# A change to a kernel

A Trainium2 kernel in raw Bass. Each change is traced through the code before it is run; then its result is given, and at the end why.

## The reference

~~~python
import numpy as np
import jax
import jax.numpy as jnp
def _softmax(x, axis=-1):
    return jax.nn.softmax(x, axis=axis)
def _gelu(x):
    return jax.nn.gelu(x, approximate=True)
def _silu(x):
    return jax.nn.silu(x)
def _sigmoid(x):
    return jax.nn.sigmoid(x)
def _layernorm(x, axis=-1, eps=1e-5):
    m = jnp.mean(x, axis=axis, keepdims=True)
    v = jnp.var(x, axis=axis, keepdims=True)
    return (x - m) / jnp.sqrt(v + eps)
def _scatter_add(tgt, idx, src, axis=0):
    return tgt.at[idx].add(src)
def _segment_sum(src, seg, n):
    return jax.ops.segment_sum(src, seg, n)
kernel_name = 'mk_adj_preln_d1_adj_256_915fe2'
def setup_inputs(seed: int = 0):
    np.random.seed(seed)
    _w = jnp.asarray
    def _rec_inputs():
        import jax
        import jax.numpy as jnp
        _gk = jax.random.key(seed)
        x = -0.0005207 + 1.001 * jax.random.normal(jax.random.fold_in(_gk, 1), (8192, 256), jnp.float32)
        _w = (1.0 + jnp.arange(8192, dtype=jnp.float32)) ** -0.5
        _w = _w / _w.mean()
        _pij = jnp.clip(0.00195312 * _w[:, None] * _w[None, :], 0.0, 1.0)
        _a = jax.random.uniform(jax.random.fold_in(_gk, 2), (8192, 8192)) < _pij
        adj = _a.astype(jnp.int32)
        return x, adj
    x, adj = _rec_inputs()
    def _L0_gnn_setup():
        import jax, jax.numpy as jnp
        import numpy as np
        N, D = (8192, 256)
        NEG_BIG = -9000000000000000.0
        key = jax.random.key(seed)
        k1, k2, k3 = jax.random.split(key, 3)
        h = jax.random.normal(k1, (N, D), dtype=jnp.float32)
        adj = jax.random.randint(k2, (N, N), 0, 2, dtype=jnp.int32)
        bound = np.sqrt(6.0 / (2 * D + 1)).astype(np.float32)
        a = jax.random.uniform(k3, (2 * D, 1), dtype=jnp.float32, minval=-bound, maxval=bound)
        return {'h': h, 'adj': adj, 'a': a}
    _L0_gnn_all = _L0_gnn_setup()
    _L0_gnn_in = {k: v for k, v in _L0_gnn_all.items() if k in ('a', )}
    del _L0_gnn_all
    return {
        "x": x,
        "adj": adj,
        "L0_gnn_a": _L0_gnn_in["a"],
    }
def reference(x, adj, L0_gnn_a):
    import jax
    import jax.numpy as jnp
    def _L0_gnn_ref(h, adj, a):
        import jax, jax.numpy as jnp
        import numpy as np
        N, D = (8192, 256)
        NEG_BIG = -9000000000000000.0
        d = h.shape[1]
        h1 = h @ a[:d]
        h2 = h @ a[d:]
        e = jax.nn.leaky_relu(h1 + h2.T, negative_slope=0.01)
        attention = jnp.where(adj > 0, e, NEG_BIG)
        attention = jax.nn.softmax(attention, axis=1)
        return attention @ h
    h = jnp.maximum(_layernorm(x, axis=-1), 0.0)
    x = x + _L0_gnn_ref(h, adj, L0_gnn_a)
    return x
_drawn_inputs = setup_inputs
def setup_inputs(seed=0):
    import zlib
    import numpy as np
    out = dict(_drawn_inputs(seed))
    spreads = {}
    factors = {}
    for name, (base, spread) in spreads.items():
        noise = np.random.default_rng([zlib.crc32(name.encode()), seed]).standard_normal(out[name].shape)
        drawn = base * np.exp(spread * noise) if base else spread * noise
        out[name] = jnp.asarray(drawn.astype(out[name].dtype))
    for name, factor in factors.items():
        out[name] = (out[name] * factor).astype(out[name].dtype)
    return out
~~~

## The kernel

This version passes the check below.

~~~python
import concourse.bass as bass
from concourse import mybir
from contextlib import ExitStack
def masked_graph_attention(nc, x, adj, a, out):
    f32, f32r, i32, i8 = mybir.dt.float32, mybir.dt.float32r, mybir.dt.int32, mybir.dt.int8
    f8 = mybir.dt.float8e5
    ALU = mybir.AluOpType
    ACT = mybir.ActivationFunctionType
    ds = bass.ds
    P = 128
    N, D = x.shape
    G = 4
    BLK = P * G
    NB = N // BLK
    NI = NB // 2
    NT = N // P
    CI, PI = 2, 4
    CB, PB = CI * NI, PI * NI
    NTOT = NB * NI
    PAIR = 2 * BLK
    WC = D + 2
    HL, LL = 4, 2
    PS = 320
    ENDING = {0: [0, 1], 1: [2], 2: [3], 3: []}
    EPS = 1e-5
    SLOPE = 0.01
    HEADROOM = 35.0
    x_v = x.rearrange("(c p e) d -> c p (e d)", p=P, e=G)
    x_w = x.rearrange("(c p e) d -> c p e d", p=P, e=G)
    out_v = out.rearrange("(c p e) d -> c p (e d)", p=P, e=G)
    adj_v = adj.rearrange("(b p t) j -> b p t j", p=P, t=G)
    a_row = a.rearrange("k o -> o k")
    ctx = ExitStack()
    with ctx:
        def sb(name, shape, dt):
            return ctx.enter_context(nc.sbuf_tensor(name, shape, dt))
        def pb(name, shape, dt):
            return ctx.enter_context(nc.psum_tensor(name, shape, dt))
        def sem(name):
            return ctx.enter_context(nc.semaphore(name))
        h_hi = sb("h_hi", [P, NT, WC], f32r)
        h_lo = sb("h_lo", [P, NT, WC], f32r)
        adj_in = sb("adj_in", [P, CI, G, BLK], i32)
        mask8 = sb("mask8", [P, CI, G, BLK], f8)
        mask_words = mask8[:, :, :, :].rearrange("p c t j -> p (c t j)").bitcast(f32).rearrange(
            "p (c t w) -> p c t w", c=CI, t=G)
        E = sb("E", [P, 2, PAIR], f32)
        W = sb("W", [P, 2, PAIR], f32)
        w_hi = sb("w_hi", [P, HL, PAIR], f32r)
        w_lo = sb("w_lo", [P, LL, PAIR], f32r)
        r_rep = sb("r_rep", [P, 2, BLK], f32)
        ident = sb("ident", [P, P], f32)
        ones = sb("ones", [P, P], f32)
        a_rep = r_rep[:, 1, 0:2 * D]
        xb = sb("xb", [P, G, D], f32)
        hb = sb("hb", [P, G, D], f32)
        x_bufs = {1: W[:, 0, :].rearrange("p (e d) -> p e d", e=G)}
        h_bufs = {1: E[:, 1, :].rearrange("p (e d) -> p e d", e=G)}
        hmean, hshare = hb[:, 0, :], hb[:, 1, :]
        rb_later = hb[:, 2:4, :].rearrange("p a (u i) -> p (a u) i", i=P)
        rb_first = W[:, 1, 0:BLK].rearrange("p (t i) -> p t i", t=G)
        stage = sb("stage", [P, G, WC], f32)
        r_all = sb("r_all", [P, NT], f32)
        q_all = sb("q_all", [P, NT], f32)
        bst = sb("bst", [P, G, 6], f32)
        mv = sb("mv", [P, G, 2], f32)
        rstd = sb("rstd", [P, G], f32)
        nmean = sb("nmean", [P, G], f32)
        shift = sb("shift", [P, G], f32)
        zeros = sb("zeros", [P, G], f32)
        mhalf = sb("mhalf", [P, G], f32)
        h12 = sb("h12", [P, 2, G], f32)
        anorm = sb("anorm", [P, 2], f32)
        nshift = sb("nshift", [P, 2], f32)
        nsum = sb("nsum", [P, 1], f32)
        floor = sb("floor", [P, 1], f32)
        eps = sb("eps", [P, G], f32)
        d_now = sb("d_now", [P, G], f32)
        half = sb("half", [P, 2], f32)
        zrow = sb("zrow", [P, G], f32)
        den = sb("den", [P, G], f32)
        rinv = sb("rinv", [P, G], f32)
        acc = pb("acc", [P, G, 512], f32)
        T = pb("T", [P, CI, BLK], f32)
        T8 = T[:, :, :].rearrange("p c w -> p (c w)").bitcast(i8).rearrange("p (c i e) -> p c e i", c=CI, e=G)
        rep = pb("rep", [P, BLK], f32)
        hs_ps = pb("hs_ps", [P, 512], f32)
        junk = rep[:, :].rearrange("p (u d) -> p u d", u=2)
        s_a = sem("a_loaded")
        s_adj = [sem(f"adj_loaded{i}") for i in range(CI)]
        s_x = sem("x_loaded")
        s_x1 = sem("x1_loaded")
        s_const = sem("constants_ready")
        s_pool = sem("pool_step")
        s_mask = sem("mask_ready")
        s_gate = sem("convert_gate")
        s_vgate = sem("aggregate_gate")
        s_T = sem("mask_transposed")
        s_e = sem("e_ready")
        s_w = sem("w_ready")
        s_hi = sem("hi_ready")
        s_lo = sem("lo_ready")
        s_lop = sem("lo_pool_ready")
        s_used = sem("pair_used")
        s_acc = sem("acc_done")
        s_free = sem("acc_evacuated")
        s_den = sem("den_step")
        s_rinv = sem("rinv_ready")
        s_fin = sem("finish_step")
        s_y = sem("rows_normalised")
        s_o = sem("out_ready")
        s_stored = sem("x_buffer_free")
        s_rb = sem("rb_ready")
        s_rep = sem("rep_ready")
        s_rr = sem("r_rep_ready")
        s_bn = sem("bn_done")
        s_st = sem("stats_ready")
        s_rs = sem("rstd_ready")
        s_z = sem("normed")
        s_dot = sem("row_sums_done")
        s_ex = sem("exps_ready")
        s_hsum = sem("h_summed")
        s_hh = sem("h_hi_ready")
        s_hl = sem("h_lo_ready")
        s_ns = sem("nshift_ready")
        s_fl = sem("floor_ready")
        s_hs = sem("hsum_ready")
        block = ctx.enter_context(nc.Block())
        def run(eng, iteration):
            def one(b, first_block, last_block):
                iteration(b, 0, first_block, last_block, True, False)
                with eng.Fori(1, NI - 1) as it:
                    iteration(b, it, first_block, last_block, False, False)
                iteration(b, NI - 1, first_block, last_block, False, True)
            one(0, True, False)
            with eng.Fori(1, NB - 1) as b:
                one(b, False, False)
            one(NB - 1, False, True)
        @block.sync
        def _(sp):
            def load_x(c):
                if isinstance(c, int):
                    if c >= 2:
                        sp.wait_ge(s_z, 1 if c == 2 else c)
                    sp.dma_start(x_bufs.get(c, xb[:, :, :]), x_w[c]).then_inc(s_x1 if c == 1 else s_x, 16)
                else:
                    sp.wait_ge(s_z, c)
                    sp.dma_start(xb[:, :, :], x_w[c]).then_inc(s_x, 16)
            def load_adj(b, it, kc, wait):
                n = b * NI + it
                if wait:
                    sp.wait_ge(s_mask, n * CI + kc - 1)
                sp.dma_start(adj_in[:, kc, :, :], adj_v[b, :, :, ds((it * CI + kc) * BLK, BLK)]).then_inc(
                    s_adj[kc], 16)
            def iteration(b, it, first_block, last_block, first, last):
                for kc in range(CI):
                    if first_block:
                        c = it * CI + kc
                        load_x(c)
                        if first and kc == 0:
                            sp.dma_start(a_rep, a_row.partition_broadcast(P)).then_inc(s_a, 16)
                    load_adj(b, it, kc, not (first_block and first))
                if last and first_block:
                    sp.wait_ge(s_z, NB)
                    sp.sem_inc(s_stored, 16)
            run(sp, iteration)
            sp.wait_ge(s_stored, 16 * (NB + 1))
        @block.gpsimd
        def _(pool):
            nc.gpsimd.memset(ident[:], 0.0).then_inc(s_pool, 1)
            nc.gpsimd.memset(ones[:], 1.0)
            nc.gpsimd.memset(mhalf[:], -0.5)
            nc.gpsimd.memset(half[:], 0.5)
            nc.gpsimd.memset(eps[:], EPS)
            nc.gpsimd.memset(zeros[:], 0.0)
            nc.gpsimd.memset(h_hi[:, :, D + 1:WC].bitcast(f32), 0.0)
            nc.gpsimd.memset(h_lo[:, :, D + 1:WC].bitcast(f32), 0.0)
            pool.wait_ge(s_pool, 1)
            nc.gpsimd.affine_select(out=ident[:], in_=ident[:], compare_op=ALU.not_equal, fill=1.0, base=0,
                                    pattern=[[-1, P]], channel_multiplier=1).then_inc(s_const, 1)
            pool.wait_ge(s_const, 1)
            pool.wait_ge(s_dot, 2)
            nc.gpsimd.tensor_tensor(nshift[:], anorm[:], half[:], ALU.pow).then_inc(s_pool, 1)
            pool.wait_ge(s_pool, 2)
            nc.gpsimd.tensor_scalar(anorm[:], nshift[:], -(1.0 - SLOPE) * float(D) ** 0.5, HEADROOM,
                                    ALU.mult, ALU.add).then_inc(s_pool, 1)
            pool.wait_ge(s_pool, 3)
            nc.gpsimd.tensor_scalar(nshift[:], anorm[:], 0.0, None, ALU.min).then_inc(s_pool, 1)
            pool.wait_ge(s_pool, 4)
            nc.gpsimd.tensor_tensor(nsum[:], nshift[:, 0:1], nshift[:, 1:2], ALU.add).then_inc(s_ns, 1)
            def norm(c):
                pool.wait_ge(s_st, c + 1)
                if not isinstance(c, int) or c > 0:
                    pool.wait_ge(s_z, c)
                nc.gpsimd.tensor_tensor(rstd[:], mv[:, :, 1], eps[:], ALU.add).then_inc(s_pool, 1)
                nc.gpsimd.tensor_tensor(nmean[:], zeros[:], mv[:, :, 0], ALU.subtract)
                pool.wait_ge(s_pool, 2 * c + 5)
                nc.gpsimd.tensor_tensor(rstd[:], rstd[:], mhalf[:], ALU.pow).then_inc(s_pool, 1)
                pool.wait_ge(s_pool, 2 * c + 6)
                nc.gpsimd.tensor_tensor(shift[:], nmean[:], rstd[:], ALU.mult).then_inc(s_rs, 1)
            def spread_r(b):
                if isinstance(b, int) and b == 0:
                    pool.wait_ge(s_ex, 1)
                else:
                    if isinstance(b, int) and b == 1:
                        pool.wait_ge(s_hl, NB)
                        pool.wait_ge(s_hsum, NB)
                    pool.wait_ge(s_rep, b)
                pool.wait_ge(s_const, 1)
                rb = rb_first if isinstance(b, int) and b == 0 else rb_later
                nc.gpsimd.tensor_copy(rb, r_all[:, ds(G * b, G)].unsqueeze(2).to_broadcast([P, G, P])
                                      ).then_inc(s_rb, 1)
            def subtract(g, k, early):
                pool.wait_ge(s_hi, g + 1)
                if not early:
                    pool.wait_ge(s_used, g + 1 - LL)
                nc.gpsimd.tensor_tensor(w_lo[:, k % LL, PAIR - PS:PAIR], W[:, k % 2, PAIR - PS:PAIR],
                                        w_hi[:, k % HL, PAIR - PS:PAIR].bitcast(f32), ALU.subtract).then_inc(s_lop, 1)
            def finish(b, t):
                i = G * b + t
                if t == 0:
                    pool.wait_ge(s_x, 16 * (NB + b))
                pool.wait_ge(s_y, i + 1)
                nc.gpsimd.tensor_tensor(xb[:, t, :], xb[:, t, :], stage[:, t, 0:D], ALU.add).then_inc(s_fin, 1)
                pool.wait_ge(s_fin, i + 1)
                nc.gpsimd.tensor_tensor(xb[:, t, :], xb[:, t, :], hshare, ALU.add).then_inc(s_o, 1)
            def iteration(b, it, first_block, last_block, first, last):
                n = b * NI + it
                if first and not last_block and first_block:
                    norm(0)
                    norm(1)
                    spread_r(0)
                if (last if first_block else first) and not last_block:
                    spread_r(b + 1)
                for k in range(PI):
                    if first_block and not last:
                        c = it * CI + k // 2 + 2
                        if k % 2 == 0:
                            norm(c)
                    subtract(n * PI + k, k, first_block and first and k < LL)
                    if last and not first_block:
                        for t in ENDING[k]:
                            finish(b - 1, t)
            run(pool, iteration)
            for t in range(G):
                finish(NB - 1, t)
        @block.scalar
        def _(act):
            act.wait_ge(s_ns, 1)
            nc.scalar.activation(floor[:], nsum[:], ACT.Exp).then_inc(s_fl, 1)
            def h_rows(c):
                h = h_bufs.get(c, hb) if isinstance(c, int) else hb
                xs = x_bufs.get(c, xb) if isinstance(c, int) else xb
                act.wait_ge(s_rs, c + 1)
                if not isinstance(c, int) or c > 1:
                    act.wait_ge(s_hl, 1 if isinstance(c, int) and c == 2 else c)
                    act.wait_ge(s_hsum, 1 if isinstance(c, int) and c == 2 else c)
                for e in range(G):
                    last = nc.scalar.activation(h[:, e, :], xs[:, e, :], ACT.Relu, bias=shift[:, e:e + 1],
                                                scale=rstd[:, e:e + 1])
                last.then_inc(s_z, 1)
            def exps(c):
                k = ds(G * c, G)
                act.wait_ge(s_dot, 2 * G * (c + 1) + 2)
                if not isinstance(c, int) or c > 0:
                    act.wait_ge(s_hl, c)
                nc.scalar.activation(d_now[:], h12[:, 1, :], ACT.Exp, scale=SLOPE)
                nc.scalar.activation(r_all[:, k], h12[:, 0, :], ACT.Exp, bias=nshift[:, 0:1], scale=1.0 - SLOPE)
                nc.scalar.activation(q_all[:, k], h12[:, 1, :], ACT.Exp, bias=nshift[:, 1:2], scale=1.0 - SLOPE
                                     ).then_inc(s_ex, 1)
            def round_h(c):
                h = h_bufs.get(c, hb) if isinstance(c, int) else hb
                act.wait_ge(s_ex, c + 1)
                for e in range(G):
                    nc.scalar.activation(h_hi[:, ds(G * c + e, 1), 0:D].rearrange("p o d -> p (o d)"), h[:, e, :],
                                         ACT.Copy, scale=d_now[:, e:e + 1])
                nc.scalar.activation(h_hi[:, ds(G * c, G), D], d_now[:], ACT.Copy).then_inc(s_hh, 1)
            def convert(n, kc, wait):
                act.wait_ge(s_adj[kc], 16 * (n + 1))
                if wait:
                    act.wait_ge(s_T, n * CI + kc - 1)
                act.sem_inc(s_gate, 1)
                nc.scalar.activation(mask8[:, kc, :, :].rearrange("p t j -> p (t j)"),
                                     adj_in[:, kc, :, :].rearrange("p t j -> p (t j)"),
                                     ACT.Copy, bias=-0.5, scale=1.0, saturate=False).then_inc(s_mask, 1)
            def round_w(g, k, wait):
                act.wait_ge(s_w, g + 1)
                if wait:
                    act.wait_ge(s_used, g + 1 - HL)
                nc.scalar.activation(w_hi[:, k % HL, :], W[:, k % 2, :], ACT.Copy).then_inc(s_hi, 1)
            def copy_r(b):
                if isinstance(b, int) and b == 1:
                    act.wait_ge(s_dot, 2 * G * NB + 2)
                act.wait_ge(s_rep, b + 1)
                nc.scalar.activation(r_rep[:, b % 2, :], rep[:, :], ACT.Copy).then_inc(s_rr, 1)
            def evacuate(b):
                for t in range(G):
                    if t < G - 1:
                        act.wait_ge(s_acc, (G - 1) * b + t + 1)
                    else:
                        act.wait_ge(s_used, (b + 1) * PB)
                    if t == 0:
                        if not isinstance(b, int) or b > 0:
                            act.wait_ge(s_o, G * b)
                    nc.scalar.activation(stage[:, t, :], acc[:, t, 0:WC], ACT.Copy).then_inc(s_free, 1)
            def normalise(b, t):
                i = G * b + t
                if t == 0:
                    act.wait_ge(s_rinv, b + 1)
                if not isinstance(b, int) or i > 0:
                    act.wait_ge(s_o, i)
                nc.scalar.activation(stage[:, t, 0:D], stage[:, t, 0:D], ACT.Copy, scale=rinv[:, t:t + 1])
                nc.scalar.activation(hshare, hmean, ACT.Copy, scale=zrow[:, t:t + 1]).then_inc(s_y, 1)
            def load_x_again(b):
                act.wait_ge(s_stored, 16 * (b + 1))
                act.dma_start(xb[:, :, :].rearrange("p e d -> p (e d)"), x_v[b]).then_inc(s_x, 16)
            def store(b):
                act.wait_ge(s_o, G * (b + 1))
                act.dma_start(out_v[b], xb[:, :, :].rearrange("p e d -> p (e d)")).then_inc(s_stored, 16)
            def iteration(b, it, first_block, last_block, first, last):
                n = b * NI + it
                if first_block and first:
                    h_rows(0)
                    h_rows(1)
                    exps(0)
                    round_h(0)
                    convert(0, 0, False)
                    copy_r(0)
                    exps(1)
                    round_h(1)
                for kc in range(CI):
                    if not (last_block and last and kc == 1):
                        convert(n + (kc + 1) // CI, (kc + 1) % CI, not (first_block and first and kc == 0))
                    for k in (2 * kc, 2 * kc + 1):
                        if last and first_block and k == 1:
                            copy_r(b + 1)
                            if first_block:
                                act.wait_ge(s_hsum, NB)
                                act.wait_ge(s_hl, NB)
                                nc.scalar.activation(hmean, hs_ps[:, 0:D], ACT.Copy, scale=1.0 / N
                                                     ).then_inc(s_hs, 1)
                        if first_block and not last and k % 2 == 1:
                            exps(it * CI + kc + 2)
                            round_h(it * CI + kc + 2)
                        round_w(n * PI + k, k, not (first_block and first))
                        if last and not first_block:
                            for t in ENDING[k]:
                                normalise(b - 1, t)
                        if first_block and not last and k % 2 == 0:
                            h_rows(it * CI + kc + 2)
                        if first and not first_block and k == 1:
                            evacuate(b - 1)
                if last and not first_block:
                    store(b - 1)
                if first and not first_block:
                    load_x_again(b - 1)
                    if not last_block:
                        copy_r(b + 1)
            run(act, iteration)
            evacuate(NB - 1)
            load_x_again(NB - 1)
            for t in range(G):
                normalise(NB - 1, t)
            store(NB - 1)
        @block.vector
        def _(dve):
            def stats(c):
                xs = x_bufs.get(c, xb) if isinstance(c, int) else xb
                if isinstance(c, int) and c == 1:
                    dve.wait_ge(s_x1, 16)
                else:
                    dve.wait_ge(s_x, 16 if isinstance(c, int) and c == 0 else 16 * c)
                if not isinstance(c, int) or c > 0:
                    dve.wait_ge(s_rs, c)
                for e in range(G):
                    last = nc.vector.bn_stats(bst[:, e, :], xs[:, e, :])
                last.then_inc(s_bn, 1)
                dve.wait_ge(s_bn, c + 1)
                dve.sem_inc(s_vgate, 1)
                for e in range(G):
                    last = nc.vector.bn_aggr(mv[:, e, :], bst[:, e, :])
                last.then_inc(s_st, 1)
            def scores(c):
                h = h_bufs.get(c, hb) if isinstance(c, int) else hb
                dve.wait_ge(s_z, c + 1)
                if not isinstance(c, int) or c > 0:
                    dve.wait_ge(s_ex, c)
                for e in range(G):
                    for j in range(2):
                        dve.wait_ge(s_dot, 2 * G * c + 2 * e + j + 1)
                        nc.vector.scalar_tensor_tensor(junk[:, j, :], h[:, e, :], 1.0, a_rep[:, j * D:(j + 1) * D],
                                                       ALU.mult, ALU.mult, accum_out=h12[:, j, e:e + 1]
                                                       ).then_inc(s_dot, 1)
            def rest_h(c):
                h = h_bufs.get(c, hb) if isinstance(c, int) else hb
                dve.wait_ge(s_hh, c + 1)
                nc.vector.tensor_tensor(h_lo[:, ds(G * c, G), D], d_now[:],
                                        h_hi[:, ds(G * c, G), D].bitcast(f32), ALU.subtract)
                for e in range(G):
                    tile = ds(G * c + e, 1)
                    last = nc.vector.scalar_tensor_tensor(
                        h_lo[:, tile, 0:D].rearrange("p o d -> p (o d)"), h[:, e, :], d_now[:, e:e + 1],
                        h_hi[:, tile, 0:D].rearrange("p o d -> p (o d)").bitcast(f32), ALU.mult, ALU.subtract)
                last.then_inc(s_hl, 1)
            def factors(b, c, g, k):
                if not isinstance(g, int) or g > 1:
                    dve.wait_ge(s_w, g - 1)
                elif g == 1:
                    dve.wait_ge(s_hl, 2)
                    dve.wait_ge(s_hsum, 2)
                for u in range(2):
                    e = 2 * (k % 2) + u
                    last = nc.vector.tensor_scalar(E[:, k % 2, u * BLK:(u + 1) * BLK], r_rep[:, b % 2, :],
                                                   q_all[:, ds(G * c + e, 1)], floor[:], ALU.mult, ALU.max)
                last.then_inc(s_e, 1)
            def weights(c_tot, g, k, wait):
                dve.wait_ge(s_T, c_tot + 1)
                dve.wait_ge(s_e, g + 1)
                if wait:
                    dve.wait_ge(s_lo, g - 1)
                    dve.wait_ge(s_lop, g - 1)
                elif k == 0:
                    dve.wait_ge(s_z, 2)
                    dve.wait_ge(s_st, 2)
                kc = k // 2
                e0 = 2 * (k % 2)
                nc.vector.scalar_tensor_tensor(W[:, k % 2, :].rearrange("p (e i) -> p e i", e=2),
                                               T8[:, kc, e0:e0 + 2, :], 0.0,
                                               E[:, k % 2, :].rearrange("p (e i) -> p e i", e=2),
                                               ALU.is_gt, ALU.mult).then_inc(s_w, 1)
            def subtract(g, k, early):
                dve.wait_ge(s_hi, g + 1)
                if not early:
                    dve.wait_ge(s_used, g + 1 - LL)
                nc.vector.tensor_tensor(w_lo[:, k % LL, 0:PAIR - PS], W[:, k % 2, 0:PAIR - PS],
                                        w_hi[:, k % HL, 0:PAIR - PS].bitcast(f32), ALU.subtract).then_inc(s_lo, 1)
            def denominators(b):
                dve.wait_ge(s_free, G * (b + 1))
                if not isinstance(b, int) or b > 0:
                    dve.wait_ge(s_y, G * b)
                nc.vector.tensor_scalar(zrow[:], stage[:, :, D], 0.0, None, ALU.is_equal).then_inc(s_den, 1)
                dve.wait_ge(s_den, 2 * b + 1)
                nc.vector.tensor_tensor(den[:], zrow[:], stage[:, :, D], ALU.add).then_inc(s_den, 1)
                dve.wait_ge(s_den, 2 * b + 2)
                nc.vector.reciprocal(rinv[:], den[:]).then_inc(s_rinv, 1)
            dve.wait_ge(s_a, 16)
            for j in range(2):
                nc.vector.scalar_tensor_tensor(junk[:, j, :], a_rep[:, j * D:(j + 1) * D], 1.0,
                                               a_rep[:, j * D:(j + 1) * D], ALU.mult, ALU.mult,
                                               accum_out=anorm[:, j:j + 1]).then_inc(s_dot, 1)
            stats(0)
            stats(1)
            scores(0)
            rest_h(0)
            dve.wait_ge(s_fl, 1)
            dve.wait_ge(s_rr, 1)
            factors(0, 0, 0, 0)
            scores(1)
            rest_h(1)
            def iteration(b, it, first_block, last_block, first, last):
                n = b * NI + it
                for k in range(PI):
                    kc = k // 2
                    g = n * PI + k
                    c = it * CI + kc
                    prologue = first_block and not last
                    if not (first_block and first and k < 2):
                        subtract(g - 2, (k + 2) % 4, first_block and first)
                    if k < PI - 1:
                        factors(b, it * CI + (k + 1) // 2, g + 1, k + 1)
                    elif not last:
                        factors(b, it * CI + CI, g + 1, 0)
                    elif not last_block:
                        dve.wait_ge(s_rr, b + 2)
                        factors(b + 1, 0, g + 1, 0)
                    if first_block and k % 2 == 0 and (not last or k == 0) and not (first and k == 0):
                        rest_h(c + 1)
                    if prologue and k % 2 == 0:
                        stats(c + 2)
                    if prologue and k % 2 == 1:
                        scores(c + 2)
                    weights(n * CI + kc, g, k, not (first_block and first and k < 2))
                if first and not first_block:
                    denominators(b - 1)
            run(dve, iteration)
            for k in range(2, 4):
                subtract(NTOT * PI - 4 + k, k, False)
            denominators(NB - 1)
        @block.tensor
        def _(pe):
            pe.wait_ge(s_const, 1)
            def transpose_mask(n, kc, wait):
                g = n * CI + kc
                pe.wait_ge(s_mask, g + 1)
                if wait:
                    pe.wait_ge(s_w, 2 * (g - 1))
                for t in range(G):
                    last = nc.tensor.transpose(T[:, kc, t * P:(t + 1) * P], mask_words[:, kc, t, :], ident[:])
                last.then_inc(s_T, 1)
            def lay_out_r(b):
                pe.wait_ge(s_rb, b + 1)
                if not isinstance(b, int) or b > 0:
                    pe.wait_ge(s_rr, b)
                rb = rb_first if isinstance(b, int) and b == 0 else rb_later
                for t in range(G):
                    last = nc.tensor.transpose(rep[:, t * P:(t + 1) * P], rb[:, t, :], ident[:])
                last.then_inc(s_rep, 1)
            def sum_h(c, start, stop):
                h = h_bufs.get(c, hb) if isinstance(c, int) else hb
                pe.wait_ge(s_z, c + 1)
                for e in range(G):
                    last = nc.tensor.matmul(hs_ps[:, 0:D], ones[:], h[:, e, :], start=start and e == 0,
                                            stop=stop and e == G - 1, skip_group_check=True)
                last.then_inc(s_hsum, 1)
            def products(b, c, g, k, start, stop, fresh):
                pe.wait_ge(s_hi, g + 1)
                pe.wait_ge(s_lo, g + 1)
                pe.wait_ge(s_lop, g + 1)
                for t in range(G):
                    if start and not fresh:
                        pe.wait_ge(s_free, G * (b - 1) + t + 1)
                    for u in range(2):
                        tile = G * c + 2 * (k % 2) + u
                        cols = slice(u * BLK + t * P, u * BLK + (t + 1) * P)
                        rhs_hi = h_hi[:, ds(tile, 1), :].rearrange("p o w -> p (o w)")
                        rhs_lo = h_lo[:, ds(tile, 1), :].rearrange("p o w -> p (o w)")
                        nc.tensor.matmul(acc[:, t, 0:WC], w_hi[:, k % HL, cols], rhs_hi,
                                         start=start and u == 0, stop=False)
                        nc.tensor.matmul(acc[:, t, 0:WC], w_hi[:, k % HL, cols], rhs_lo, start=False, stop=False)
                        last = nc.tensor.matmul(acc[:, t, 0:WC], w_lo[:, k % LL, cols], rhs_hi,
                                                start=False, stop=stop and u == 1)
                    if stop and t < G - 1:
                        last.then_inc(s_acc, 1)
                last.then_inc(s_used, 1)
            def iteration(b, it, first_block, last_block, first, last):
                n = b * NI + it
                if first_block and first:
                    lay_out_r(0)
                    transpose_mask(0, 0, False)
                    sum_h(0, True, False)
                    sum_h(1, False, False)
                    transpose_mask(0, 1, False)
                if last and first_block:
                    lay_out_r(b + 1)
                for k in range(PI):
                    kc = k // 2
                    c = it * CI + kc
                    if first_block:
                        if not last and k % 2 == 0:
                            sum_h(c + 2, False, False)
                        pe.wait_ge(s_hl, c + 1)
                    products(b, c, n * PI + k, k, first and k == 0, last and k == PI - 1, first_block)
                    if k % 2 == 0 and not (last_block and last):
                        transpose_mask(n + 1, kc, True)
                    if k == 1 and first and not first_block and not last_block:
                        lay_out_r(b + 1)
            run(pe, iteration)
_INS = ['x', 'adj', 'L0_gnn_a']
def kernel(**inputs):
    import numpy as _np
    import concourse.bacc as _bacc
    from concourse import mybir as _mybir
    from concourse.bass_utils import run_bass_kernel_spmd as _run
    nc = _bacc.Bacc("TRN2", target_bir_lowering=False, num_devices=1)
    arrays, args = {}, []
    for name in _INS:
        v = _np.ascontiguousarray(inputs[name])
        arrays[f"in_{name}_dram"] = v
        args.append(nc.dram_tensor(f"in_{name}_dram", v.shape, _mybir.dt.from_np(v.dtype), kind="ExternalInput").ap())
    shape = inputs["x"].shape
    args.append(nc.dram_tensor("out_dram", shape, _mybir.dt.from_np(_np.dtype("float32")), kind="ExternalOutput").ap())
    masked_graph_attention(nc, *args)
    r = _run(nc, [arrays], core_ids=[0])
    return r.results[0]["out_dram"]
~~~

## The check

Each version is built for the chip and then run in the instruction-level simulator with its race detector on. The run must end, and the outputs must be finite and agree with the reference within bounds. A version can fail by a data race, a semaphore race, a deadlock, NaN or inf, wrong values, a read of memory that it has not written, or a refusal by the build. The simulator fills memory that was never written with NaN and refuses most reads of bytes that still belong to an earlier tile. The race detector takes semaphore waits and drains, with what follows from them, as order. Queue order serves between TensorE's matmuls and transposes, except in the row-tile case below; on another engine it does not order a compute instruction's write after an earlier compute instruction's read, whatever the distance. It also counts as data races, when nothing orders them, two engines on one PSUM bank and 32-partition quadrant, reads included; two matmuls from different row tiles of one tiling mode into one bank and quadrant; and two Pool instructions in which different Q7 cores both read or both write the same 16 partitions, the cores being counted from each operand's start partition. A wait on an engine's compute instruction covers its earlier compute instructions. Most reads of SBUF or PSUM bytes last written under another tensor's name are refused, padding included.

## Change 1, to the kernel above

~~~diff
--- before.py
+++ after.py
@@ -21,6 +21,7 @@
     WC = D + 2
     HL, LL = 4, 2
     PS = 320
+    PS0 = 768
     ENDING = {0: [0, 1], 1: [2], 2: [3], 3: []}
     EPS = 1e-5
     SLOPE = 0.01
@@ -50,7 +51,7 @@
         w_lo = sb("w_lo", [P, LL, PAIR], f32r)
         r_rep = sb("r_rep", [P, 2, BLK], f32)
         ident = sb("ident", [P, P], f32)
-        ones = sb("ones", [P, P], f32)
+        ones = sb("ones", [P, P], f32r)
         a_rep = r_rep[:, 1, 0:2 * D]
         xb = sb("xb", [P, G, D], f32)
         hb = sb("hb", [P, G, D], f32)
@@ -62,6 +63,7 @@
         stage = sb("stage", [P, G, WC], f32)
         r_all = sb("r_all", [P, NT], f32)
         q_all = sb("q_all", [P, NT], f32)
+        f_all = sb("f_all", [P, NT], f32)
         bst = sb("bst", [P, G, 6], f32)
         mv = sb("mv", [P, G, 2], f32)
         rstd = sb("rstd", [P, G], f32)
@@ -73,9 +75,7 @@
         anorm = sb("anorm", [P, 2], f32)
         nshift = sb("nshift", [P, 2], f32)
         nsum = sb("nsum", [P, 1], f32)
-        floor = sb("floor", [P, 1], f32)
         eps = sb("eps", [P, G], f32)
-        d_now = sb("d_now", [P, G], f32)
         half = sb("half", [P, 2], f32)
         zrow = sb("zrow", [P, G], f32)
         den = sb("den", [P, G], f32)
@@ -123,8 +123,7 @@
         s_hh = sem("h_hi_ready")
         s_hl = sem("h_lo_ready")
         s_ns = sem("nshift_ready")
-        s_fl = sem("floor_ready")
-        s_hs = sem("hsum_ready")
+        s_mean = sem("h_mean_ready")
         block = ctx.enter_context(nc.Block())
         def run(eng, iteration):
             def one(b, first_block, last_block):
@@ -168,13 +167,14 @@
         @block.gpsimd
         def _(pool):
             nc.gpsimd.memset(ident[:], 0.0).then_inc(s_pool, 1)
-            nc.gpsimd.memset(ones[:], 1.0)
+            nc.gpsimd.memset(ones[:].bitcast(f32), 1.0)
             nc.gpsimd.memset(mhalf[:], -0.5)
             nc.gpsimd.memset(half[:], 0.5)
             nc.gpsimd.memset(eps[:], EPS)
             nc.gpsimd.memset(zeros[:], 0.0)
+            nc.gpsimd.memset(h_hi[:, :, D:D + 1].bitcast(f32), 1.0)
             nc.gpsimd.memset(h_hi[:, :, D + 1:WC].bitcast(f32), 0.0)
-            nc.gpsimd.memset(h_lo[:, :, D + 1:WC].bitcast(f32), 0.0)
+            nc.gpsimd.memset(h_lo[:, :, D:WC].bitcast(f32), 0.0)
             pool.wait_ge(s_pool, 1)
             nc.gpsimd.affine_select(out=ident[:], in_=ident[:], compare_op=ALU.not_equal, fill=1.0, base=0,
                                     pattern=[[-1, P]], channel_multiplier=1).then_inc(s_const, 1)
@@ -182,7 +182,7 @@
             pool.wait_ge(s_dot, 2)
             nc.gpsimd.tensor_tensor(nshift[:], anorm[:], half[:], ALU.pow).then_inc(s_pool, 1)
             pool.wait_ge(s_pool, 2)
-            nc.gpsimd.tensor_scalar(anorm[:], nshift[:], -(1.0 - SLOPE) * float(D) ** 0.5, HEADROOM,
+            nc.gpsimd.tensor_scalar(anorm[:], nshift[:], -float(D) ** 0.5, HEADROOM,
                                     ALU.mult, ALU.add).then_inc(s_pool, 1)
             pool.wait_ge(s_pool, 3)
             nc.gpsimd.tensor_scalar(nshift[:], anorm[:], 0.0, None, ALU.min).then_inc(s_pool, 1)
@@ -210,12 +210,18 @@
                 rb = rb_first if isinstance(b, int) and b == 0 else rb_later
                 nc.gpsimd.tensor_copy(rb, r_all[:, ds(G * b, G)].unsqueeze(2).to_broadcast([P, G, P])
                                       ).then_inc(s_rb, 1)
-            def subtract(g, k, early):
+            def rest_h(c):
+                h = h_bufs.get(c, hb) if isinstance(c, int) else hb
+                pool.wait_ge(s_hh, c + 1)
+                tiles = ds(G * c, G)
+                nc.gpsimd.tensor_tensor(h_lo[:, tiles, 0:D], h[:, :, :], h_hi[:, tiles, 0:D].bitcast(f32),
+                                        ALU.subtract).then_inc(s_hl, 1)
+            def subtract(g, k, early, ps):
                 pool.wait_ge(s_hi, g + 1)
                 if not early:
                     pool.wait_ge(s_used, g + 1 - LL)
-                nc.gpsimd.tensor_tensor(w_lo[:, k % LL, PAIR - PS:PAIR], W[:, k % 2, PAIR - PS:PAIR],
-                                        w_hi[:, k % HL, PAIR - PS:PAIR].bitcast(f32), ALU.subtract).then_inc(s_lop, 1)
+                nc.gpsimd.tensor_tensor(w_lo[:, k % LL, PAIR - ps:PAIR], W[:, k % 2, PAIR - ps:PAIR],
+                                        w_hi[:, k % HL, PAIR - ps:PAIR].bitcast(f32), ALU.subtract).then_inc(s_lop, 1)
             def finish(b, t):
                 i = G * b + t
                 if t == 0:
@@ -230,6 +236,8 @@
                     norm(0)
                     norm(1)
                     spread_r(0)
+                    rest_h(0)
+                    rest_h(1)
                 if (last if first_block else first) and not last_block:
                     spread_r(b + 1)
                 for k in range(PI):
@@ -237,7 +245,10 @@
                         c = it * CI + k // 2 + 2
                         if k % 2 == 0:
                             norm(c)
-                    subtract(n * PI + k, k, first_block and first and k < LL)
+                        else:
+                            rest_h(c)
+                    subtract(n * PI + k, k, first_block and first and k < LL,
+                             PS0 if first_block and not (last and k >= 2) else PS)
                     if last and not first_block:
                         for t in ENDING[k]:
                             finish(b - 1, t)
@@ -246,15 +257,12 @@
                 finish(NB - 1, t)
         @block.scalar
         def _(act):
-            act.wait_ge(s_ns, 1)
-            nc.scalar.activation(floor[:], nsum[:], ACT.Exp).then_inc(s_fl, 1)
             def h_rows(c):
                 h = h_bufs.get(c, hb) if isinstance(c, int) else hb
                 xs = x_bufs.get(c, xb) if isinstance(c, int) else xb
                 act.wait_ge(s_rs, c + 1)
                 if not isinstance(c, int) or c > 1:
                     act.wait_ge(s_hl, 1 if isinstance(c, int) and c == 2 else c)
-                    act.wait_ge(s_hsum, 1 if isinstance(c, int) and c == 2 else c)
                 for e in range(G):
                     last = nc.scalar.activation(h[:, e, :], xs[:, e, :], ACT.Relu, bias=shift[:, e:e + 1],
                                                 scale=rstd[:, e:e + 1])
@@ -262,19 +270,15 @@
             def exps(c):
                 k = ds(G * c, G)
                 act.wait_ge(s_dot, 2 * G * (c + 1) + 2)
-                if not isinstance(c, int) or c > 0:
-                    act.wait_ge(s_hl, c)
-                nc.scalar.activation(d_now[:], h12[:, 1, :], ACT.Exp, scale=SLOPE)
+                if isinstance(c, int) and c == 0:
+                    act.wait_ge(s_ns, 1)
                 nc.scalar.activation(r_all[:, k], h12[:, 0, :], ACT.Exp, bias=nshift[:, 0:1], scale=1.0 - SLOPE)
-                nc.scalar.activation(q_all[:, k], h12[:, 1, :], ACT.Exp, bias=nshift[:, 1:2], scale=1.0 - SLOPE
-                                     ).then_inc(s_ex, 1)
+                nc.scalar.activation(f_all[:, k], h12[:, 1, :], ACT.Exp, bias=nsum[:], scale=SLOPE)
+                nc.scalar.activation(q_all[:, k], h12[:, 1, :], ACT.Exp, bias=nshift[:, 1:2]).then_inc(s_ex, 1)
             def round_h(c):
                 h = h_bufs.get(c, hb) if isinstance(c, int) else hb
-                act.wait_ge(s_ex, c + 1)
-                for e in range(G):
-                    nc.scalar.activation(h_hi[:, ds(G * c + e, 1), 0:D].rearrange("p o d -> p (o d)"), h[:, e, :],
-                                         ACT.Copy, scale=d_now[:, e:e + 1])
-                nc.scalar.activation(h_hi[:, ds(G * c, G), D], d_now[:], ACT.Copy).then_inc(s_hh, 1)
+                act.wait_ge(s_z, c + 1)
+                nc.scalar.activation(h_hi[:, ds(G * c, G), 0:D], h[:, :, :], ACT.Copy).then_inc(s_hh, 1)
             def convert(n, kc, wait):
                 act.wait_ge(s_adj[kc], 16 * (n + 1))
                 if wait:
@@ -323,33 +327,32 @@
                     h_rows(0)
                     h_rows(1)
                     exps(0)
-                    round_h(0)
                     convert(0, 0, False)
                     copy_r(0)
+                    round_h(0)
+                    round_h(1)
                     exps(1)
-                    round_h(1)
                 for kc in range(CI):
                     if not (last_block and last and kc == 1):
                         convert(n + (kc + 1) // CI, (kc + 1) % CI, not (first_block and first and kc == 0))
                     for k in (2 * kc, 2 * kc + 1):
                         if last and first_block and k == 1:
                             copy_r(b + 1)
-                            if first_block:
-                                act.wait_ge(s_hsum, NB)
-                                act.wait_ge(s_hl, NB)
-                                nc.scalar.activation(hmean, hs_ps[:, 0:D], ACT.Copy, scale=1.0 / N
-                                                     ).then_inc(s_hs, 1)
                         if first_block and not last and k % 2 == 1:
                             exps(it * CI + kc + 2)
-                            round_h(it * CI + kc + 2)
                         round_w(n * PI + k, k, not (first_block and first))
                         if last and not first_block:
                             for t in ENDING[k]:
                                 normalise(b - 1, t)
                         if first_block and not last and k % 2 == 0:
                             h_rows(it * CI + kc + 2)
+                            round_h(it * CI + kc + 2)
                         if first and not first_block and k == 1:
                             evacuate(b - 1)
+                if last and first_block:
+                    act.wait_ge(s_hsum, NB)
+                    act.wait_ge(s_hl, NB)
+                    nc.scalar.activation(hmean, hs_ps[:, 0:D], ACT.Copy, scale=1.0 / N).then_inc(s_mean, 1)
                 if last and not first_block:
                     store(b - 1)
                 if first and not first_block:
@@ -391,27 +394,16 @@
                         nc.vector.scalar_tensor_tensor(junk[:, j, :], h[:, e, :], 1.0, a_rep[:, j * D:(j + 1) * D],
                                                        ALU.mult, ALU.mult, accum_out=h12[:, j, e:e + 1]
                                                        ).then_inc(s_dot, 1)
-            def rest_h(c):
-                h = h_bufs.get(c, hb) if isinstance(c, int) else hb
-                dve.wait_ge(s_hh, c + 1)
-                nc.vector.tensor_tensor(h_lo[:, ds(G * c, G), D], d_now[:],
-                                        h_hi[:, ds(G * c, G), D].bitcast(f32), ALU.subtract)
-                for e in range(G):
-                    tile = ds(G * c + e, 1)
-                    last = nc.vector.scalar_tensor_tensor(
-                        h_lo[:, tile, 0:D].rearrange("p o d -> p (o d)"), h[:, e, :], d_now[:, e:e + 1],
-                        h_hi[:, tile, 0:D].rearrange("p o d -> p (o d)").bitcast(f32), ALU.mult, ALU.subtract)
-                last.then_inc(s_hl, 1)
             def factors(b, c, g, k):
                 if not isinstance(g, int) or g > 1:
                     dve.wait_ge(s_w, g - 1)
                 elif g == 1:
                     dve.wait_ge(s_hl, 2)
-                    dve.wait_ge(s_hsum, 2)
+                    dve.wait_ge(s_dot, 4 * G + 2)
                 for u in range(2):
                     e = 2 * (k % 2) + u
                     last = nc.vector.tensor_scalar(E[:, k % 2, u * BLK:(u + 1) * BLK], r_rep[:, b % 2, :],
-                                                   q_all[:, ds(G * c + e, 1)], floor[:], ALU.mult, ALU.max)
+                                                   q_all[:, ds(G * c + e, 1)], f_all[:, ds(G * c + e, 1)], ALU.mult, ALU.max)
                 last.then_inc(s_e, 1)
             def weights(c_tot, g, k, wait):
                 dve.wait_ge(s_T, c_tot + 1)
@@ -428,12 +420,12 @@
                                                T8[:, kc, e0:e0 + 2, :], 0.0,
                                                E[:, k % 2, :].rearrange("p (e i) -> p e i", e=2),
                                                ALU.is_gt, ALU.mult).then_inc(s_w, 1)
-            def subtract(g, k, early):
+            def subtract(g, k, early, ps):
                 dve.wait_ge(s_hi, g + 1)
                 if not early:
                     dve.wait_ge(s_used, g + 1 - LL)
-                nc.vector.tensor_tensor(w_lo[:, k % LL, 0:PAIR - PS], W[:, k % 2, 0:PAIR - PS],
-                                        w_hi[:, k % HL, 0:PAIR - PS].bitcast(f32), ALU.subtract).then_inc(s_lo, 1)
+                nc.vector.tensor_tensor(w_lo[:, k % LL, 0:PAIR - ps], W[:, k % 2, 0:PAIR - ps],
+                                        w_hi[:, k % HL, 0:PAIR - ps].bitcast(f32), ALU.subtract).then_inc(s_lo, 1)
             def denominators(b):
                 dve.wait_ge(s_free, G * (b + 1))
                 if not isinstance(b, int) or b > 0:
@@ -451,12 +443,10 @@
             stats(0)
             stats(1)
             scores(0)
-            rest_h(0)
-            dve.wait_ge(s_fl, 1)
+            dve.wait_ge(s_ex, 1)
             dve.wait_ge(s_rr, 1)
             factors(0, 0, 0, 0)
             scores(1)
-            rest_h(1)
             def iteration(b, it, first_block, last_block, first, last):
                 n = b * NI + it
                 for k in range(PI):
@@ -465,7 +455,11 @@
                     c = it * CI + kc
                     prologue = first_block and not last
                     if not (first_block and first and k < 2):
-                        subtract(g - 2, (k + 2) % 4, first_block and first)
+                        subtract(g - 2, (k + 2) % 4, first_block and first, PS0 if first_block else PS)
+                    if first_block and k == 1:
+                        dve.wait_ge(s_ex, c + 2)
+                    if first_block and k == 3 and not last:
+                        dve.wait_ge(s_ex, c + 2)
                     if k < PI - 1:
                         factors(b, it * CI + (k + 1) // 2, g + 1, k + 1)
                     elif not last:
@@ -473,8 +467,6 @@
                     elif not last_block:
                         dve.wait_ge(s_rr, b + 2)
                         factors(b + 1, 0, g + 1, 0)
-                    if first_block and k % 2 == 0 and (not last or k == 0) and not (first and k == 0):
-                        rest_h(c + 1)
                     if prologue and k % 2 == 0:
                         stats(c + 2)
                     if prologue and k % 2 == 1:
@@ -484,7 +476,7 @@
                     denominators(b - 1)
             run(dve, iteration)
             for k in range(2, 4):
-                subtract(NTOT * PI - 4 + k, k, False)
+                subtract(NTOT * PI - 4 + k, k, False, PS)
             denominators(NB - 1)
         @block.tensor
         def _(pe):
@@ -506,11 +498,12 @@
                     last = nc.tensor.transpose(rep[:, t * P:(t + 1) * P], rb[:, t, :], ident[:])
                 last.then_inc(s_rep, 1)
             def sum_h(c, start, stop):
-                h = h_bufs.get(c, hb) if isinstance(c, int) else hb
-                pe.wait_ge(s_z, c + 1)
                 for e in range(G):
-                    last = nc.tensor.matmul(hs_ps[:, 0:D], ones[:], h[:, e, :], start=start and e == 0,
-                                            stop=stop and e == G - 1, skip_group_check=True)
+                    for part, h in enumerate((h_hi, h_lo)):
+                        last = nc.tensor.matmul(hs_ps[:, 0:D], ones[:],
+                                                h[:, ds(G * c + e, 1), 0:D].rearrange("p o d -> p (o d)"),
+                                                start=start and e == 0 and part == 0,
+                                                stop=stop and e == G - 1 and part == 1, skip_group_check=True)
                 last.then_inc(s_hsum, 1)
             def products(b, c, g, k, start, stop, fresh):
                 pe.wait_ge(s_hi, g + 1)
@@ -537,8 +530,6 @@
                 if first_block and first:
                     lay_out_r(0)
                     transpose_mask(0, 0, False)
-                    sum_h(0, True, False)
-                    sum_h(1, False, False)
                     transpose_mask(0, 1, False)
                 if last and first_block:
                     lay_out_r(b + 1)
@@ -546,9 +537,9 @@
                     kc = k // 2
                     c = it * CI + kc
                     if first_block:
-                        if not last and k % 2 == 0:
-                            sum_h(c + 2, False, False)
                         pe.wait_ge(s_hl, c + 1)
+                        if k % 2 == 0:
+                            sum_h(c, first and k == 0, last and k == 2)
                     products(b, c, n * PI + k, k, first and k == 0, last and k == PI - 1, first_block)
                     if k % 2 == 0 and not (last_block and last):
                         transpose_mask(n + 1, kc, True)
~~~

### Trace

1. Hunks in order.
 - `PS0 = 768`: new split width of `w_lo`. `ones` becomes f32r.
 - `f_all` [P, NT] is added; `floor` and `d_now` go.
 - `s_fl` and `s_hs` go; `s_mean` comes.
 - Pool memsets: `ones` through bitcast, `h_hi` column D = 1.0, `h_lo` columns D to WC = 0. The norm factor changes to `-sqrt(D)`.
 - Pool gains `rest_h`, and `subtract` gets `ps`.
 - ACT: the floor exp goes; `h_rows` loses its `s_hsum` wait; `exps` is rewritten; `round_h` is a plain copy waiting on `s_z`; the order changes; `hmean` moves to the end of the last block-0 iteration.
 - DVE: `rest_h` goes; `factors` uses `f_all`; waits on `s_ex` appear; `subtract` gets `ps`.
 - PE: `sum_h` reads `h_hi` and `h_lo`, after `s_hl`.

2. Mathematics. The weight is max(exp(0.99h1+n0)·exp(h2+n1), exp(0.01h2+n0+n1)). The true weight is exp(0.01h1)·max(exp(0.99h1+h2), exp(0.01h2)) per row, with the common factor exp(n0+n1). The row factor 0.01h1 cancels in the softmax. `r` uses `nshift[:,0]`, `q` uses `nshift[:,1]`, `f` uses `nsum`: consistent. Column D holds 1, so acc column D is the weight sum.

3. Range. HEADROOM 35 against |h|·|a|: shift = min(0, 35 − 16·|a_half|). |a| is about sqrt(256·bound²/3), bound² = 6/513, so |a| is about 1.0 and 16·|a| about 16. The shift is 0. Values stay modest.

4. Operands. `ones` f32r with `h_hi` f32r: both match. `h_lo` written as f32r by Pool. `tensor_tensor` with 3-D operands [P,4,256] matches: `h_lo[:, tiles, 0:D]`, `h[:, :, :]`, and `h_hi` bitcast. Is `h` for c=0 `hb`, the tensor, sliced well; for c=1 a view [P,4,256]. `f_all[:, ds(...)]` is a pointer scalar as `q_all` is. The matmul N=256, one bank, f32r. `ones` is written by memset through a bitcast, same form as `h_hi` pad columns, which the matmul read before.

5. Who orders the memsets for their new readers? PE waits `s_const` ≥ 1, incremented after the memsets on Pool; a wait covers earlier ones. `h_lo` column D is memset only, read by PE after it. Does `round_h` overlap column D? It writes 0:D only. ACT's first reads: `nsum` after `s_ns`. Space: +256 bytes for `f_all`, −20: growth small.

6. `exps(c)`. It waits `s_dot` ≥ 8(c+1)+2. `nshift` and `nsum` are covered by `s_ns` ≥ 1 at c=0. `s_ns` is on the last Pool op and covers earlier ones. The `h12` overwrite by `scores(c)` waits `s_ex` ≥ c, whose increment is on the last of the three. The removed `s_hl` wait guarded `d_now` only.

7. Startup order. ACT: h_rows(0), h_rows(1), exps(0), convert, copy_r(0), round_h(0), round_h(1), exps(1). Pool: norm(0), norm(1), spread_r(0) waits `s_ex` ≥ 1, then rest_h(0) waits `s_hh` 1, rest_h(1) waits `s_hh` 2. PE lay_out_r(0) waits `s_rb`; copy_r waits `s_rep`. No loop. DVE: scores(0) waits z 1; `s_ex` 1; `s_rr` 1; factors(0); scores(1) waits z 2, ex 1. scores(1) uses junk = `rep`, after `s_rr` 1. exps(1) needs dot 18: given. DVE then iteration k=0: factors g=1 waits hl 2 and dot 18; writes `E[:,1]`, which is h_bufs[1]. Readers of h_bufs[1]: round_h(1) (before rest_h(1), hl 2), rest_h(1), scores(1) dot 18 on itself. PE sum_h no longer reads h. Good. `a_rep` = `r_rep[:,1]` still read by scores until copy_r(1), which waits `s_dot` 2G·NB+2: kept.

8. `factors` k=1 at g=1 reads `q_all`, `f_all` for c=0 tiles 2,3: written by exps(0), `s_ex` 1. At k=1, factors for c=1 (it·2+1): wait `s_ex` ≥ c+2, c = 0 there, so 2. Good. At k=3, c=1 and the next is c=2: wait 3 = c+2. In a middle trip it: k=1, c=2it, wait 2it+2 covers exps(2it+1). k=3: c=2it+1, wait 2it+3 covers exps(2it+2). On the last trip k=1 waits 2·7+2 = 16 = NB: exps(15), issued at it=6. Good.

9. Deadlock on k=3: exps(2it+2) is issued on ACT at kc=0, k=1 of the same trip, before round_w k=1. It waits `s_dot` for scores(2it+2), which DVE does at k=1 after factors and before weights k=1. DVE at k=1 waits `s_ex` ≥ 2it+2: exps(2it+1), issued at ACT k=3 of the previous trip, fed by scores(2it+1) at DVE k=3 of that trip. At k=3 the wait is for exps(2it+2), whose scores came at k=1. At DVE k=1, subtract(g−2) waits `s_hi` g−1, fine. No cycle.

10. ACT's k=2 in a first trip: h_rows(c+2) at k=0 after round_w(0). h_rows(2) waits `s_rs` 3, `s_hl` 1. Pool: norm(2) at k=0 before subtract. norm(2) waits `s_st` 3 (DVE stats(2) at k=0, before weights) and `s_z` 2. stats(2) waits `s_x` 32: sp loads x(2) after `s_z` 2. c=3: load waits z 3; norm(3) at Pool k=2 after rest_h(2) at k=1. rest_h(2) waits `s_hh` 3, from round_h(2) after h_rows(2). Then Pool subtract(1), needing `s_hi` 2. ACT exps(2) at k=1 waits scores(2): DVE k=1, waiting z 3. Fine.

11. h_rows(c) overwrites `hb`. Readers of `hb` for c−1: round_h (ACT itself), rest_h (`s_hl`), scores(c−1) on DVE. For c=3: wait `s_hl` ≥ 3; `hb` holds h(2) read by scores(2) on DVE. Does anything order it? Previously `s_hl` came after DVE rest_h, which followed scores. Now ACT's own exps(2) waits `s_dot` 8·3+2 = 26 and precedes h_rows(3) in ACT (k=1 before k=2). For c=4, exps(3) at k=3 precedes h_rows(4). For c=2, exps(0) precedes, `hb` held h(0). Closed: ACT's own wait.

12. `hb` readers vs round_h: same-engine read then write by h_rows(c+1). round_h(c) increments `s_hh`, Pool rest_h waits it, then `s_hl` ≥ c+1, which h_rows(c+1) waits. Closed. For h_rows(2): `s_hl` 1 implies `s_hh` 1. round_h(1) reads `E[:,1]`; DVE waits hl 2.

13. x_bufs[1] = `W[:,0]`, `rb_first` = `W[:,1,0:512]`. weights k=0 waits z 2, st 2. weights(1) writes `W[:,1]`: `rb_first` read by PE, `s_rr` 1 waited. Held as before.

14. Pool's `s_hl` wait chain: spread_r(1) at last trip waits `s_hl` NB, `s_hsum` NB: `rb_later` = `hb[:,2:4]`. This is the order `if last if first_block`: at the start of the last trip, Pool waits `s_hsum` ≥ 16. But sum_h(c) now runs at PE k=0 and k=2 of the trip. Last trip it=7: sum_h(14) at k=0, sum_h(15) at k=2. PE's lay_out_r(1) comes at the top of the last trip, before k=0: `pe.wait_ge(s_rb, 2)`. `s_rb` 2 comes from Pool's spread_r(1), which waits `s_hsum` ≥ 16.

15. Counting `s_hsum` at that point: sum_h is called once per k in {0,2} for it = 0..6, c = 0..13, giving 14 increments. PE is parked in lay_out_r(1) for `s_rb` 2, Pool is parked in spread_r(1) for `s_hsum` 16. Sum_h(14) and sum_h(15) sit behind PE's wait. NI = NB/2 = 8 with N=8192, BLK=512, NB=16, so the numbers hold. Does the diff alter Pool's `spread_r` wait? The hunk shows the context from `rb = rb_first` only; the lines `pool.wait_ge(s_hl, NB)` and `pool.wait_ge(s_hsum, NB)` stand unchanged. In the old code the sums ran two chunks ahead (`sum_h(c + 2)`, plus 0 and 1 up front), giving 16 before the last trip. Now the cycle is certain.

16. The rest, briefly. PS0 split: Pool gets `PS0` for g up to last trip k<2; DVE's subtract(g−2) in block 0 runs for g−2 up to last k=1 with PS0, and in block 1's first trip k=0,1 with PS, matching Pool's k≥2. `hmean` writes `hb[:,0]` with waits on hl and hsum.

17. Weighing. Everything before the last trip of block 0 looks ordered. There PE waits for Pool and Pool for PE, on every schedule, with no other increment of `s_hsum` or `s_rb`. The forecast is a hang.

Verdict before the run: it deadlocks (chance of passing: 3 in 100).

### Result

The version deadlocked.

~~~text
DeadlockException: Deadlock detected!
simulate(): machine quiescent with 7 timeline(s) still parked — deadlock:
  Core 0: PL waits for PE, PE waits for PL.
  The program has branches, so an instruction said to be still to come may never run.
  Core 0: PL is stuck at I-392 (EventSemaphore, just before kernel.py:211): h_summed (Sem134) is 14 and must be >= 16. PE I-2706 (Matmult, kernel.py:503) would add 1, but comes 12 instructions after I-2693, where PE is stuck; 1 more instruction would add to it.
  Core 0: PE is stuck at I-2693 (EventSemaphore, just before kernel.py:498): rb_ready (Sem125) is 1 and must be >= 2. PL I-393 (TensorCopy, kernel.py:211) would add 1, but comes 1 instruction after I-392, where PL is stuck; 1 more instruction would add to it.
  Core 0: DVE is stuck at I-1682 (TensorScalarPtr, kernel.py:419): lo_pool_ready (Sem115) is 28 and must be >= 29. PL I-396 (TensorTensor, kernel.py:223) would add 1, but comes 3 instructions after I-392, where PL is stuck; 27 more instructions would add to it.
  Core 0: ACT is stuck at I-838 (Activation, kernel.py:299): rep_ready (Sem126) is 1 and must be >= 2. PE I-2697 (Matmult, kernel.py:498) would add 1, but comes 4 instructions after I-2693, where PE is stuck; 1 more instruction would add to it.
  Core 0: SP is stuck at I-3894 (FusedRegOps, just before kernel.py:152): mask_ready (Sem107) is 16 and must be >= 17. ACT I-845 (Activation, kernel.py:287) would add 1, but comes 4 instructions after I-838, where ACT is stuck; 11 more instructions would add to it.
~~~

## Trying a fix

Steps 14 and 15 found this. `h_summed` is stuck at 14 of 16 for PL in `spread_r(1)`, and `rb_ready` at 1 of 2 for PE in `lay_out_r(1)`, ahead of the last two sums. Since `sum_h` no longer reads `hb`, the Pool wait protects nothing and should go.

~~~diff
--- before.py
+++ after.py
@@ -205,5 +205,4 @@
                     if isinstance(b, int) and b == 1:
                         pool.wait_ge(s_hl, NB)
-                        pool.wait_ge(s_hsum, NB)
                     pool.wait_ge(s_rep, b)
                 pool.wait_ge(s_const, 1)
~~~

Pool then releases `rb_ready`, and PE reaches both remaining sums without needing anything that ACT does after its wait for 16. `rb_later` still follows `rest_h(15)` and `round_h(15)` through `s_hl`, and `scores(15)` through `exps(15)`, `round_w(27)` and the Pool's `s_hi` wait for 28. `lay_out_r(1)` inherits that order for `junk`. The remaining risk is a fault in block 1 or in the values, which the hang hid; the split widths agree there. Chance of passing: 87 in 100.

The patched version passed the check.

The run confirms that removing the Pool wait ends the deadlock, and that the check finds no race or wrong value in what the hang had hidden; the patched version was not run on a chip. The patch cures the fault and keeps the whole change: it adds no order and gives up no overlap. The order of `scores(15)` before `rb_later` is indirect and has two paths: ACT's `exps(15)` waits for it before `round_w(27)`, and it also stands on DVE ahead of the `weights` of g = 27, whose `s_w` increment `round_w(27)` waits for.

## Why change 1 failed

The rule comes from the code and the message: an in-order queue must not wait for an increment that stands behind another queue's wait for something the first queue releases only later. Before the change `sum_h` ran two chunks ahead, so all sixteen sums preceded `lay_out_r(1)`. A chip would hang as well; the Trainium skill's hang-debugging page lists an unsatisfiable set of semaphore waits as a cause (not run).

The trace in hindsight. Steps 14 and 15 decided it, and both hold. The recount agrees: two sums in each of seven trips give 14, where the old code had 2 + 14 = 16. The failing run also settles that the startup and middle trips of block 0 run without a deadlock, since `lo_pool_ready` reached 28, the count of g = 0 to 27. The patched version clears the rest under the check. The deciding Pool wait lay outside the first diff's hunks but stood printed in the full kernel, so step 15 rested on no guess.

To carry over. When a change delays the producer of a counted semaphore, recount its value at every remaining wait for a full total, and see whether the missing increments stand behind a wait for something that the waiter releases only after its own wait. When such a wait guarded a buffer, list the buffer's current readers before choosing whether to drop or replace it.
